# A change to a kernel

A Trainium2 kernel in raw Bass. Each change is traced through the code before it is run; then its result is given, and at the end why.

## The inputs

From the reference program:

~~~python
kernel_name = 'mk_gnn_resnorm_d4_gnn_r32_f1be43'
~~~

The reference program's inputs, by name, type and shape:

~~~text
x: float32 [3125, 128]
src: int32 [50000]
dst: int32 [50000]
edge_attr_128: float32 [50000, 128]
edge_weight: float32 [50000]
L0_gnn_globals_g: float32 [1, 128]
L0_gnn_W_e_k: float32 [128, 128]
L0_gnn_W_e_b: float32 [128]
L0_gnn_eps: float32 [1, 1]
L0_gnn_W1: float32 [256, 512]
L0_gnn_b1: float32 [512]
L0_gnn_W2: float32 [512, 128]
L0_gnn_b2: float32 [128]
L1_gnn_W_self0: float32 [128, 128]
L1_gnn_W_neigh0: float32 [128, 128]
L1_gnn_b0: float32 [128]
L1_gnn_W_self1: float32 [128, 128]
L1_gnn_W_neigh1: float32 [128, 128]
L1_gnn_b1: float32 [128]
L2_gnn_W: float32 [128, 128]
L2_gnn_gamma: float32 [128]
L2_gnn_beta: float32 [128]
L3_gnn_Wq: float32 [8, 128, 16]
L3_gnn_bq: float32 [8, 16]
L3_gnn_Wk: float32 [8, 128, 16]
L3_gnn_bk: float32 [8, 16]
L3_gnn_Wv: float32 [8, 128, 16]
L3_gnn_bv: float32 [8, 16]
L3_gnn_We: float32 [8, 16]
L3_gnn_Wskip: float32 [8, 128, 16]
L3_gnn_bskip: float32 [8, 16]
L3_gnn_Wo: float32 [128, 128]
L3_gnn_bo: float32 [128]
L3_gnn_gamma: float32 [128]
L3_gnn_beta: float32 [128]
~~~

## The kernel

This version passes the check below. Parts that the changes do not touch are left out, as marked.

~~~python
# ... lines 1 to 3 stand in the diff
F32 = mybir.dt.float32
I32 = mybir.dt.int32
U32 = mybir.dt.uint32
BF16 = mybir.dt.bfloat16
U16 = mybir.dt.uint16
ALU = mybir.AluOpType
ACT = mybir.ActivationFunctionType
AX = mybir.AxisListType
P = 128
D = 128
N, E = 3125, 50000
NT = -(-N // P)
NP = NT * P
TB = 7
NB = 56
ET = TB * NB
EP = ET * P
BW = TB * P
TK = 4
TP = ET // TK
H, HD = 8, 16
QW = D + H
MW = D + 2 * H
RW = MW + H
SW = MW + H + 1
ES = 4
KS = 8
RS = 2
BANK = 512
PT = BANK // MW
TM = TB // PT * PT
NS = 5
BIG = 1.0e30
WB = 16
BLOCKS = NP // WB
HB = BLOCKS // 2
ITEMS = ET + BLOCKS - 1
# ... lines 41 to 60 stand in the diff
    deepest = max(lag for lag, _ in sections)
    assert deepest <= slots and count % slots == 0
    for step in range(head * slots):
        for lag, do in sections:
            if step >= lag:
# ... lines 66 to 70 left out
    for step in range(count, count + deepest):
# ... lines 72 to 74 left out
class Products:
    def __init__(self, sem, stage, slots, names):
        self.slots = slots
        self.of = {name: sem(f"{stage}_{name}") for name in (names + " held").split()}
    def credit(self, eng):
        for s in self.of.values():
            eng.sem_inc(s, self.slots)
    def __getitem__(self, name):
        return self.of[name]
    def ready(self, eng, name, n):
        eng.wait_ge(self.of[name], n + (1 + self.slots))
    def hold(self, eng):
        eng.sem_inc(self.of["held"], 1)
    def free(self, eng, name, n, slots=None):
        eng.wait_ge(self.of[name], n + (1 + self.slots - (slots or self.slots)))
# ... lines 90 to 96 left out
    def ready(self, eng, name, n):
        eng.wait_ge(self.of[name], n + 1)
    def free(self, eng, name, n, slots):
        if n >= slots:
            eng.wait_ge(self.of[name], n - slots + 1)
def in_steps(first, end, sections):
    for step in range(first, end + max(lag for lag, _ in sections)):
        for lag, do in sections:
            if first <= step - lag < end:
                do(step - lag)
def gnn_kernel(nc, xp, srccol, dstcol, dstflat, dsthead, lasthead, headtail, wcol, edgesT, wmat, wrow, wbc, gvec, out):
    ctx = ExitStack()
    with ctx:
        def sb(name, shape, dt=F32):
            return ctx.enter_context(nc.sbuf_tensor(name, shape, dt))
        stage_sems = []
        gathered = [nc.alloc_semaphore(f"gathered{s}") for s in range(KS)]
        before = [0] * KS
# ... lines 115 to 133 left out
        def dram(name, shape, dt=F32):
            return nc.dram_tensor(name, shape, dt, kind="Internal").ap()
        tab = [dram("table0", [NP, D])]
        cnt = dram("edge_counts", [NT, P, NT * P], U16)
# ... lines 138 to 149 left out
        ident = sb("ident", [P, P])
        ones = sb("ones", [P, P])
        iota = sb("iota", [P, P])
# ... lines 153 to 172 left out
        def prepare():
            with ExitStack() as st:
# ... lines 175 to 178 left out
                loaded, made, done, stored = sem("prep_loaded"), sem("prep_made"), sem("prep_done"), sem("prep_stored")
# ... lines 180 to 183 left out
                key = st.enter_context(nc.sbuf_tensor("prep_key", [TP, TK], F32))
                base = st.enter_context(nc.sbuf_tensor("prep_base", [P, NT], F32))
                with nc.Block() as block:
                    @block.sync
                    def _(sp):
# ... lines 189 to 199 left out
                        sp.wait_ge(stored, 16 * 3)
                        sp.wait_ge(loaded, 16 * 5)
                    @block.scalar
                    def _(act):
# ... lines 204 to 207 left out
                        act.dma_start(sums_att[EP:EP + P, :], zero[:, :]).then_inc(stored, 16)
                    @block.gpsimd
                    def _(pool):
# ... lines 211 to 219 left out
                        pool.affine_select(out=ident[:, :], in_=ones[:, :], compare_op=ALU.is_equal, fill=0.0,
                                           base=0, pattern=[[-1, P]], channel_multiplier=1).then_inc(made, 1)
                        pool.affine_select(out=tri[:, :], in_=ones[:, :], compare_op=ALU.is_ge, fill=0.0,
                                           base=0, pattern=[[1, P]], channel_multiplier=-1).then_inc(made, 1)
                        pool.affine_select(out=rowmask[:, :], in_=ones[:, 0:NT], compare_op=ALU.is_ge, fill=0.0,
                                           base=N - 1, pattern=[[-P, NT]], channel_multiplier=-1).then_inc(made, 1)
                    @block.vector
                    def _(dve):
# ... lines 228 to 231 left out
                        for part, x_ready, sum_ready in zip(parts, x_in, summed):
                            dve.wait_ge(x_ready, 16)
                            dve.tensor_tensor(xb[:, part, :], x_now[:, part, :],
                                              bc[:, B_EB:B_EB + 1, :].broadcast_to([P, part.stop - part.start, D]), ALU.add).then_inc(sum_ready, 1)
                        dve.wait_ge(loaded, 16 * 5)
                        dve.wait_ge(made, 8)
                        dve.tensor_tensor(same[:, :], ht[:, :, 0], ht[:, :, 1], ALU.is_equal).then_inc(made, 1)
                        dve.wait_ge(made, 9)
                        dve.scalar_tensor_tensor(key[:, :], ht[:, :, 0], 1.0, same[:, :], ALU.add, ALU.mult).then_inc(made, 1)
# ... lines 241 to 264 left out
        def degrees(stage, deg, with_rows):
            with ExitStack() as st:
                def tmp(name, dt=F32):
                    return st.enter_context(nc.sbuf_tensor(f"{stage}_{name}", [P, NT], dt))
                step, summed, clipped, rooted = sem(f"{stage}_step"), sem(f"{stage}_summed"), sem(f"{stage}_clipped"), sem(f"{stage}_rooted")
# ... lines 270 to 272 left out
                with nc.Block() as block:
# ... lines 274 to 287 left out
                    def _(dve):
                        n = [0]
                        def after(ins):
                            n[0] += 1
                            ins.then_inc(step, 1)
                            dve.wait_ge(step, n[0])
# ... lines 294 to 316 left out
            return buf[:, bass.ds(n, 1)]
        def tile_of(buf, n):
            return buf[:, bass.ds(n, 1), :].rearrange("p j f -> p (j f)")
        def front():
            with ExitStack() as outer:
# ... lines 322 to 332 stand in the diff
                end_stage()
                front_edges(f)
        def fetch(pool, f, n):
            for t in range(TF):
                at = n * TF + t
                pool.indirect_dma_start(f.ring[:, n % RB, t, 0:D], None, tab[0][:, :],
# ... lines 339 to 346 stand in the diff
                dst_f, src_t = tmp("dst_f", [NF, TF, P]), tmp("src_t", [NF, TF, P], I32)
                bits = tmp("bits", [NF, 3, TF, P], I32)
                tables = tmp("tables", [NF, 3, TF, P])
                last, last_node = tmp("last", [NF, TF]), tmp("last_node", [NF, 1])
                node_bits = tmp("node_bits", [NF, 1], I32)
                done_by, node_by = tmp("done_by", [NF, TF, BLOCKS]), tmp("node_by", [NF, NT])
                begun, node_begun = tmp("begun", [HB, 2, ITEMS]), tmp("node_begun", [NT, FI])
                end_col, end_node, end_all = tmp("end_col", [HB, 2]), tmp("end_node", [NT, 1]), tmp("end_all", [1, BLOCKS])
                blocks, at_tile, elsewhere = tmp("blocks", [P, ITEMS]), tmp("at_tile", [NF, ITEMS]), tmp("elsewhere", [P, ITEMS])
# ... lines 356 to 362 stand in the diff
                slot, over, wait_n, adds = tmp("slot", [1, FI]), tmp("over", [1, FI]), tmp("wait_n", [1, FI], I32), tmp("adds", [1, FI], I32)
                split = [slice(0, BANK), slice(BANK, ITEMS)]
                ps_end, ps_t, ps_n = bank("end"), bank("turned"), bank("node")
                ps_a, ps_b = bank("a", 2), bank("b", 2)
                dst_in, counted, dv, pe_s = sem("ft_dst_in"), sem("ft_counted"), sem("ft_dve"), sem("ft_pe")
                at, pe_at = {}, {name: k + 1 for k, name in enumerate("turned node_ends ends node_items items node_keys lo code place".split())}
                with nc.Block() as block:
# ... lines 370 to 372 left out
                    @block.gpsimd
                    def _(pool):
                        pool.iota(count[:, :], [[1, ITEMS]], base=0, channel_multiplier=0,
                                  allow_small_or_imprecise_dtypes=True).then_inc(counted, 1)
                        pool.iota(part[:, :], [[1, 1]], base=0, channel_multiplier=1,
# ... lines 378 to 384 stand in the diff
                        nc.scalar.activation(h_now[:, :, :], x_now[:, :, :], ACT.Copy, scale=one_eps[:, :])
                    @block.vector
                    def _(dve):
                        n = [0]
                        def after(ins, name=None):
                            n[0] += 1
                            ins.then_inc(dv, 1)
                            dve.wait_ge(dv, n[0])
                            if name:
                                at[name] = n[0]
# ... lines 395 to 410 left out
                        product("node_ends")
                        dve.scalar_tensor_tensor(f.free_at[:, :], ps_n[0:1, 2 * NT:2 * NT + NF], 1.0, count[0:1, 0:NF], ALU.add, ALU.add)
                        after(dve.tensor_scalar(end_node[:, :], ps_n[0:NT, NT:NT + 1], float(NF - 1), None, ALU.min))
                        after(dve.tensor_tensor(end_node[:, :], end_node[:, :], part[0:NT, :], ALU.add))
                        after(dve.tensor_scalar(node_begun[:, :], count[0:NT, 0:FI], end_node[:, :], None, ALU.is_gt), "node_begun")
# ... lines 416 to 422 stand in the diff
                        after(begins, "begun")
                        after(dve.tensor_scalar(ends_high[:, :], ends[:, 1::2], 16, None, ALU.logical_shift_left))
                        after(dve.tensor_tensor(f.end_words[:, :], ends_high[:, :], ends[:, 0::2], ALU.bitwise_or))
                        product("turned")
                        after(dve.tensor_copy(src_t[:, :, :], ps_t[0:NF, 0:TF * P].rearrange("n (t e) -> n t e", e=P)))
# ... lines 428 to 435 left out
                        product("items")
                        after(dve.tensor_copy(blocks[:, :], ps_a[:, 0:ITEMS]))
                        after(dve.tensor_tensor(at_tile[:, :], count[0:NF, :], blocks[0:NF, :], ALU.subtract))
                        for k in range(TF):
# ... lines 440 to 445 stand in the diff
                        after(dve.tensor_copy(turn[:, 0:ITEMS], blocks[0:1, :]))
                        after(dve.tensor_copy(bank_of[:, :], turn[:, :]))
                        after(dve.tensor_scalar(bank_of[:, :], bank_of[:, :], 7, None, ALU.bitwise_and))
                        after(dve.tensor_tensor(weight[:, :, :], weight[:, :, :], bank_of[:, :].rearrange("o (g k) -> o g k", k=IG), ALU.mult))
# ... lines 450 to 461 left out
                        after(dve.tensor_tensor(f.take_words[:, :], wait_n[:, :], adds[:, :], ALU.bitwise_or))
                        after(dve.tensor_scalar(adds[:, :], nodes[0:1, :], float(RW1), None, ALU.mult))
                        after(dve.tensor_scalar(wait_n[:, 0:FI // 2], adds[:, 1::2], 16, None, ALU.logical_shift_left))
                        after(dve.tensor_tensor(f.add_words[:, :], wait_n[:, 0:FI // 2], adds[:, 0::2], ALU.bitwise_or))
                        product("node_keys")
# ... lines 467 to 476 stand in the diff
                        for k in range(TF):
                            turned = nc.tensor.transpose(ps_t[0:NF, k * P:(k + 1) * P], src_f[:, k::TF], ident[:, :])
                        turned.then_inc(pe_s, 1)
                        pe.wait_ge(dv, at["node_by"])
                        nc.tensor.matmul(ps_n[0:NT, NT:NT + 1], node_by[:, :], ones[0:NF, 0:1], start=True, stop=True)
                        nc.tensor.transpose(ps_n[0:1, 2 * NT:2 * NT + NF], last_node[:, :], ident[0:NF, 0:NF]).then_inc(pe_s, 1)
                        pe.wait_ge(dv, at["done_by"])
# ... lines 484 to 490 left out
                        pe.wait_ge(dv, at["node_begun"])
                        nc.tensor.matmul(ps_n[:, 256:256 + FI], ones[0:NT, :], node_begun[:, :], start=True, stop=True).then_inc(pe_s, 1)
                        pe.wait_ge(dv, at["begun"])
# ... lines 494 to 497 left out
                        pe.wait_ge(dv, at["chosen_n"])
# ... lines 499 to 501 left out
                        pe.wait_ge(dv, at["chosen"])
                        for a, ps in ((0, ps_a), (1, ps_b), (2, ps_a)):
                            if a == 2:
                                pe.wait_ge(dv, at["lo_out"])
# ... lines 506 to 509 left out
        def front_edges(f):
            with ExitStack() as st:
                def tensor(name, shape, dt=F32):
                    return st.enter_context(nc.sbuf_tensor(f"fe_{name}", shape, dt))
                c = Counts(sem, "fe", "hot item moved taken pre least expd squared ln sig msg hot_n item_n add_n")
                landed = [sem(f"fe_landed{s}") for s in range(ER)]
                stored = [sem(f"fe_stored{s}") for s in range(2)]
                ready, cleared, begun = sem("fe_ready"), sem("fe_cleared"), sem("fe_begun")
                ring, released = f.ring, sem("fe_released")
                edge = [tensor(f"edge{s}", [P, TF * P]) for s in range(ER)]
# ... lines 520 to 522 left out
                def left(s):
                    return space[:, s * (P // 2):(s + 1) * (P // 2)].bitcast(BF16)
                def right(s):
                    return space[:, IS * P // 2 + s * (NW // 2):IS * P // 2 + (s + 1) * (NW // 2)].bitcast(BF16)
# ... lines 527 to 529 left out
                seen_at = after_hot + NW // 2 + NW
                def seen(s):
                    return space[:, seen_at + (1 - s) * (NP // 2):seen_at + (2 - s) * (NP // 2)].bitcast(U16).rearrange("p (a e) -> p a e", e=P)
                def hot_n(s):
                    return space[:, s * TF * P:(s + 1) * TF * P].rearrange("p (t e) -> p t e", e=P)
# ... lines 535 to 544 stand in the diff
                    @block.sync
                    def _(sp):
                        sp.sem_inc(c["taken"], 8)
                        for n in range(RB, NF):
                            sp.wait_ge(c["item_n"], sp.value_load(f.free_at[0:1, n - RB:n - RB + 1], min_val=1, max_val=FI))
# ... lines 550 to 556 stand in the diff
                            pool.sem_inc(begun, 1)
                            fetch(pool, f, n)
# ... lines 559 to 636 stand in the diff
                        dve.memset(none, 0.0).then_inc(ready, 1)
                        dve.tensor_copy(numbers[:, 0:P], iota[:, :])
                        for k in range(1, -(-NW // P)):
                            width = min(P, NW - k * P)
                            last = dve.tensor_scalar(numbers[:, k * P:k * P + width], iota[:, 0:width], float(k * P), None, ALU.add)
                        last.then_inc(ready, 1)
                        for k in range(8):
                            dve.memset(ps[:, k * BANK:(k + 1) * BANK], 0.0).then_inc(cleared, 1)
                        dve.memset(acc[:, :, :], 0.0)
                        dve.wait_ge(ready, 3)
                        def hot(n, s):
                            dve.tensor_scalar(right(s), numbers, f.key[:, bass.ds(n, 1)], None, ALU.is_equal)
# ... lines 649 to 691 stand in the diff
        def nodes_layer0():
            with ExitStack() as st:
                def ring(name, shape, dt=F32, slots=NS):
                    return [st.enter_context(nc.sbuf_tensor(f"n0_{name}{s}", shape, dt)) for s in range(slots)]
                def banks(name):
                    return [st.enter_context(nc.psum_tensor(f"n0_{name}{s}", [P, BANK], F32)) for s in range(2)]
# ... lines 698 to 701 left out
                with nc.Block() as block:
                    @block.tensor
                    def _(pe):
                        def turn(n):
                            c.free(pe, "ht", n, 2)
                            nc.tensor.transpose(ps_t[n % 2][:, 0:P], h_now[:, n, :], ident[:, :]).then_inc(c["tr"], 1)
# ... lines 708 to 756 left out
        def dense_layers():
            with ExitStack() as st:
                def ring(name, shape, dt=F32, slots=1):
                    return [st.enter_context(nc.sbuf_tensor(f"dl_{name}{s}", shape, dt)) for s in range(slots)]
                def banks(name):
                    return [st.enter_context(nc.psum_tensor(f"dl_{name}{s}", [P, BANK], F32)) for s in range(2)]
                c = Counts(sem, "dl", "af agg an tr at mm h deg total sq root floor inv res stat var std rstd norm scaled spread rows")
                landed = [sem(f"dl_landed{s}") for s in range(AS)]
# ... lines 765 to 772 left out
                part, rec = ring("part", [P, NT])[0], ring("rec", [P, NT])[0]
                ps_a, ps_t, ps_h = banks("psa"), banks("pst"), banks("psh")
# ... lines 775 to 779 left out
                with nc.Block() as block:
                    @block.sync
                    def _(sp):
                        for m in range(3 * NT):
                            c.free(sp, "af", m, AS)
                            sp.dma_start(au[m % AS][:, :, :], cnt[m % NT].rearrange("p (a e) -> p a e", e=P)).then_inc(landed[m % AS], 16)
# ... lines 786 to 792 left out
                    def _(pool):
                        pool.memset(zero[:, :], 0.0).then_inc(zeroed, 1)
                        for m in range(3 * NT):
                            pool.wait_ge(landed[m % AS], (m // AS + 1) * 16)
# ... lines 797 to 801 left out
                    def _(pe):
                        for q, cols_q in enumerate(quads):
# ... lines 804 to 806 left out
                            last.then_inc(c["spread"], 1)
# ... lines 808 to 820 left out
                        def turn(m):
# ... lines 822 to 847 left out
                    def _(act):
# ... lines 849 to 862 left out
                        def square(m, j):
                            c.ready(act, "h", m)
                            c.free(act, "root", j, NS)
                            nc.scalar.activation(sq[j % NS][:, :], h[m % NS][:, :], ACT.Square, accum_out=nrm[j % NS][:, 0:1]).then_inc(c["sq"], 1)
# ... lines 867 to 887 left out
                            dve.tensor_copy(rin_row[:, cols_q], ps_h[q % 2][:, 0:cols_q.stop - cols_q.start]).then_inc(c["rows"], 1)
# ... lines 889 to 938 left out
        MINE = NT * 3 // 4
# ... lines 940 to 974 left out
        def batch_norm():
            with ExitStack() as st:
# ... lines 977 to 983 left out
                def part(a, lo, hi):
# ... lines 985 to 989 left out
                with nc.Block() as block:
# ... lines 991 to 997 left out
                    def _(pool):
                        lo, hi = MINE, NT
# ... lines 1000 to 1058 left out
        def project():
            with ExitStack() as st:
                def ring(name, shape, dt=F32, slots=NS):
                    return [st.enter_context(nc.sbuf_tensor(f"n3_{name}{s}", shape, dt)) for s in range(slots)]
                c = Products(sem, "n3", NS, "idx xs tr at mm q kv skip qe qw rows_free")
                stored = [sem(f"n3_stored{s}") for s in range(NS)]
                first_in, first_u, first_out = sem("n3_first_in"), sem("n3_first_u"), sem("n3_first_out")
                idx, xs, xT = ring("idx", [P, 1], U32), ring("xs", [P, D]), ring("xT", [P, P])
                q, kv, prod = ring("q", [P, QW]), ring("kv", [P, 2 * D]), ring("prod", [P, D])
# ... lines 1068 to 1072 left out
                ps_t = st.enter_context(nc.psum_tensor("n3_pst", [P, 512], F32))
                ps = [st.enter_context(nc.psum_tensor(f"n3_ps{s}", [P, 512], F32)) for s in range(NS)]
                with nc.Block() as block:
# ... lines 1076 to 1112 left out
                    def _(pe):
                        def turn(n, s, r):
# ... lines 1115 to 1156 left out
        def edges_attention():
            with ExitStack() as st:
                def ring(name, shape, dt=F32, slots=ES):
# ... lines 1160 to 1162 left out
                landed = [sem(f"e4_landed{s}") for s in range(KS)]
                stored = [sem(f"e4_stored{s}") for s in range(KS)]
# ... lines 1165 to 1168 left out
                prod = ring("prod", [P, TB, D], slots=1)[0]
                red, wq, al = ring("red", [P, HR]), ring("wq", [P, HR]), ring("al", [P, HR])
                fs, bs, dif = ring("fs", [HR, P]), ring("bs", [HR, P]), ring("dif", [P, HR])
                msg = ring("msg", [P, TB, MW], slots=RS)
                ps_q, ps_p = (st.enter_context(nc.psum_tensor(f"e4_{k}", [P, 3 * BANK], F32)) for k in "qp")
                ps_a, ps_m = (st.enter_context(nc.psum_tensor(f"e4_{k}", [P, BANK], F32)) for k in "am")
                def in_bank(ps, t, width):
                    at = t // PT * BANK + t % PT * width
# ... lines 1177 to 1195 left out
                with nc.Block() as block:
                    @block.sync
                    def _(sp):
                        c.credit(sp)
                        def load(n, s, r):
                            c.free(sp, "mask", n, 2)
                            c.hold(sp)
                            sp.dma_start(drow[s][:, :, :].rearrange("p t e -> p (t e)"),
                                         dstflat[bass.ds(n * BW + 1, BW)].partition_broadcast(P)).then_inc(landed[s], 16)
                            c.free(sp, "fq", n, RS)
                            c.hold(sp)
                            sp.dma_start(qs[s][:, :, :], flat_rows(q_starts, n)).then_inc(landed[s], 16)
                            c.free(sp, "brk", n, ES)
                            c.hold(sp)
                            sp.dma_start(dh[s][:, :], dsthead[bass.ds(n * HR, HR), :]).then_inc(landed[s], 16)
# ... lines 1211 to 1224 left out
                    def _(pe):
# ... lines 1226 to 1233 left out
                        def turn(n, s, r):
# ... lines 1235 to 1237 left out
                            nc.tensor.transpose(ps_a[0:HR, 0:P], al[s][:, :], ident[:, :]).then_inc(c["at"], 1)
# ... lines 1239 to 1253 left out
                    def _(act):
                        def exp(n, s, r):
                            c.ready(act, "dif", n)
                            c.free(act, "p", n, RS)
                            nc.scalar.activation(msg[s][:, :, D:D + H], heads(dif[s][:, :]), ACT.Exp).then_inc(c["ex"], 1)
# ... lines 1259 to 1270 left out
                    def _(dve):
                        def message(n, s, r):
                            c.ready(dve, "ex", n)
                            dve.tensor_tensor(msg[s][:, :, D + H:MW], msg[s][:, :, D:D + H], weights(n), ALU.mult).then_inc(c["exw"], 1)
                            c.free(dve, "p", n, RS)
                            dve.tensor_tensor(msg[s][:, :, 0:D].rearrange("p t (h d) -> p t h d", d=HD),
                                              kv[s][:, :, D:2 * D].rearrange("p t (h d) -> p t h d", d=HD),
                                              msg[s][:, :, D:D + H].unsqueeze(3).broadcast_to([P, TB, H, HD]), ALU.mult).then_inc(c["exv"], 1)
# ... lines 1279 to 1306 left out
                            dve.tensor_tensor(prod[:, TM, :], one(ps_q, QW, 0, D), kv[s][:, TM, 0:D], ALU.mult).then_inc(c["prod"], 1)
# ... lines 1308 to 1316 left out
        def join_tails(scaled):
            with ExitStack() as st:
                def tmp(name, shape, dt=F32):
                    return st.enter_context(nc.sbuf_tensor(f"j_{name}", shape, dt))
# ... lines 1321 to 1352 left out
                        def after(ins):
                            n[0] += 1
                            ins.then_inc(dv, 1)
                            dve.wait_ge(dv, n[0])
# ... lines 1357 to 1385 left out
        def nodes_attention(scaled, att):
            with ExitStack() as st:
                def ring(name, shape, dt=F32, slots=NS):
                    return [st.enter_context(nc.sbuf_tensor(f"n4_{name}{s}", shape, dt)) for s in range(slots)]
# ... lines 1390 to 1574 left out
    flat = np.full((EP + 2,), -1, np.int32)
# ... lines 1576 to 1578 left out
    edges = np.zeros((D, EP), f4)
    edges[:, :E] = a["edge_attr_128"].T
    first, last = dst[0::P], dst[P - 1::P]
    after = [np.append(v[1:], np.int32(-1)) for v in (first, last)]
# ... lines 1583 to 1592 left out
    rows = [a["L0_gnn_b2"], a["L1_gnn_b0"], a["L1_gnn_b1"]] + [a["L3_gnn_bo"]]
# ... lines 1594 to 1612 left out
~~~

## The check

Each version is built for the chip and then run in the instruction-level simulator with its race detector on. The run must end, and the outputs must be finite and agree with the reference within bounds. A version can fail by a data race, a semaphore race, a deadlock, NaN or inf, wrong values, a read of memory that it has not written, or a refusal by the build. The simulator fills memory that was never written with NaN and refuses most reads of bytes that still belong to an earlier tile.

## Change 1, to the kernel above

~~~diff
--- before.py
+++ after.py
@@ -1,3 +1,4 @@
+import math
 import concourse.bass as bass
 from concourse import mybir
 from contextlib import ExitStack
@@ -41,20 +42,26 @@
 IS = 8
 IG = 8
 IGS = -(-ITEMS // IG)
+HOT = 4
 NW = NT * WB
 TF = 4
 NF = ET // TF
 FI = NF + NT - 1
-SB = 7
-RB = 42
+STEPS = IGS * IG
+EARLY = 7
+SB = 4
+U = 4
+RB = 48
 RW1 = D + 4
-ER = 3
+ER = 4
 PR = 4
 UR = 4
-NH = 3
-AHEAD = 3
+NH = 4
+SR = 2
+LAG_MSG = 2
 LAG_ADD = 2
 SPACE = 5920
+PRIMED = 48
 AS = 3
 assert TM == TB - 1 and NB % KS == 0 and KS % ES == 0 and NT % NS == 0 and EP >= E and ET == TK * TP
 def pipelined(eng, count, slots, sections, head=1):
@@ -322,11 +329,11 @@
                 def held(name, shape, dt=F32):
                     return outer.enter_context(nc.sbuf_tensor(f"fr_{name}", shape, dt))
                 f = Front()
-                f.key, f.lo = held("key", [P, ITEMS]), held("lo", [P, ITEMS])
+                f.key, f.lo = held("key", [P, STEPS]), held("lo", [P, STEPS])
                 f.bank_words, f.end_words = held("bank_words", [1, IGS], I32), held("end_words", [1, BLOCKS // 2], I32)
                 f.node_key = held("node_key", [P, FI, TF])
                 f.take_words, f.add_words = held("take_words", [1, FI], I32), held("add_words", [1, FI // 2], I32)
-                f.free_at = held("free_at", [1, NF], I32)
+                f.free_at, f.ring_at = held("free_at", [1, NF], I32), held("ring_at", [1, 3 * RB // U], I32)
                 f.ring = held("ring", [P, RB, TF, RW1])
                 f.fetched_in = [nc.alloc_semaphore(f"fr_fetched_in{s}") for s in range(SB)]
                 front_tables(f)
@@ -339,8 +346,16 @@
                                         bass.IndirectOffsetOnAxis(ap=src_i[:, at:at + 1].bitcast(U32), axis=0)).then_inc(f.fetched_in[n % SB], 16)
         def front_tables(f):
             with ExitStack() as st:
+                spare = f.ring[:, EARLY:RB, :, :].rearrange("p n t f -> p (n t f)")
+                used = [0]
                 def tmp(name, shape, dt=F32):
-                    return st.enter_context(nc.sbuf_tensor(f"ft_{name}", shape, dt))
+                    size = math.prod(shape[1:])
+                    part = spare[0:shape[0], used[0]:used[0] + size]
+                    used[0] += -(-size // 8) * 8
+                    assert used[0] <= (RB - EARLY) * TF * RW1
+                    part = part if dt == F32 else part.bitcast(dt)
+                    names = "abc"[:len(shape) - 1]
+                    return part if len(shape) == 2 else part.rearrange(f"p ({' '.join(names)}) -> p {' '.join(names)}", **dict(zip(names, shape[1:])))
                 def bank(name, n=1):
                     return st.enter_context(nc.psum_tensor(f"ft_{name}", [P, n * BANK], F32))
                 dst_t, src_f = tmp("dst_t", [NF, TF, P], I32), tmp("src_f", [P, ET])
@@ -356,7 +371,7 @@
                 chosen, number = tmp("chosen", [NF, TF, ITEMS]), tmp("number", [NF, TF])
                 nodes, at_block, chosen_n = tmp("nodes", [P, FI]), tmp("at_block", [NF, FI]), tmp("chosen_n", [NF, FI])
                 count, part = tmp("count", [P, ITEMS]), tmp("part", [P, 1])
-                turn, bank_of = tmp("turn", [1, IGS * IG]), tmp("bank_of", [1, IGS * IG], I32)
+                turn, bank_of = tmp("turn", [1, STEPS]), tmp("bank_of", [1, STEPS], I32)
                 weight, packed = tmp("weight", [1, IGS, IG]), tmp("packed", [1, IGS])
                 word, high = tmp("word", [1, IGS], I32), tmp("high", [1, IGS], I32)
                 ends, ends_high = tmp("ends", [1, BLOCKS], I32), tmp("ends_high", [1, BLOCKS // 2], I32)
@@ -378,7 +393,10 @@
                                   allow_small_or_imprecise_dtypes=True).then_inc(counted, 1)
                         pool.iota(number[:, :], [[1, TF]], base=0, channel_multiplier=TF,
                                   allow_small_or_imprecise_dtypes=True).then_inc(counted, 1)
-                        for n in range(SB):
+                        pool.iota(f.ring_at[:, :], [[0, 3], [U * TF * RW1, RB // U]], base=0, channel_multiplier=0)
+                        for n in range(EARLY):
+                            if n >= SB:
+                                pool.wait_ge(f.fetched_in[n % SB], n // SB * 16 * TF)
                             fetch(pool, f, n)
                     @block.scalar
                     def _(act):
@@ -416,7 +434,8 @@
                         product("ends")
                         dve.tensor_scalar(end_all[:, :], ps_end[0:1, 0:BLOCKS], float(ET - 1), None, ALU.min)
                         after(dve.tensor_scalar(end_col[:, :], ps_end[0:HB, BLOCKS:BLOCKS + 2], float(ET - 1), None, ALU.min))
-                        dve.scalar_tensor_tensor(ends[:, :], end_all[:, :], 1.0, count[0:1, 0:BLOCKS], ALU.add, ALU.add)
+                        after(dve.scalar_tensor_tensor(ends[:, :], end_all[:, :], 1.0, count[0:1, 0:BLOCKS], ALU.add, ALU.add))
+                        after(dve.memset(ends[:, BLOCKS - 1:BLOCKS], STEPS))
                         after(dve.scalar_tensor_tensor(end_col[:, :], count[0:HB, 0:2 * HB:HB], part[0:HB, :], end_col[:, :], ALU.add, ALU.add))
                         for c in range(2):
                             begins = dve.tensor_scalar(begun[:, c, :], count[0:HB, :], end_col[:, c:c + 1], None, ALU.is_gt)
@@ -440,6 +459,8 @@
                             choice = dve.tensor_scalar(chosen[:, k, :], at_tile[:, :], number[:, k:k + 1], None, ALU.is_equal)
                         after(choice, "chosen")
                         dve.memset(turn[:, :], float(BLOCKS - 1))
+                        dve.memset(f.key[:, ITEMS:STEPS], 4096.0)
+                        dve.memset(f.lo[:, ITEMS:STEPS], 0.0)
                         for k in range(IG):
                             last_set = dve.memset(weight[:, :, k], float(8 ** k))
                         after(last_set)
@@ -467,10 +488,10 @@
                         dve.scalar_tensor_tensor(f.node_key[:, :, :].rearrange("p i t -> p t i"), nodes[:, :].unsqueeze(1).broadcast_to([P, TF, FI]), -float(P),
                                                  ps_t[:, 0:TF * FI].rearrange("p (t i) -> p t i", i=FI), ALU.mult, ALU.add)
                         product("lo")
-                        after(dve.tensor_copy(f.lo[:, :], ps_a[:, 0:ITEMS]), "lo_out")
+                        after(dve.tensor_copy(f.lo[:, 0:ITEMS], ps_a[:, 0:ITEMS]), "lo_out")
                         product("place")
                         after(dve.tensor_tensor(elsewhere[:, :], ps_a[:, 0:ITEMS], blocks[:, :], ALU.not_equal))
-                        after(dve.scalar_tensor_tensor(f.key[:, :], elsewhere[:, :], 4096.0, ps_b[:, 0:ITEMS], ALU.mult, ALU.add))
+                        after(dve.scalar_tensor_tensor(f.key[:, 0:ITEMS], elsewhere[:, :], 4096.0, ps_b[:, 0:ITEMS], ALU.mult, ALU.add))
                     @block.tensor
                     def _(pe):
                         pe.wait_ge(dv, at["src_f"])
@@ -535,10 +556,12 @@
                 def u(s):
                     return space[:, (NH + s) * TF * P:(NH + s + 1) * TF * P]
                 assert (NH + UR) * TF * P <= seen_at + NP // 2 and seen_at + NP <= SPACE
+                flat_ring = ring[:, :, :, :].rearrange("p n t f -> p (n t f)")
+                BLOCK = TF * RW1
                 def bank_of(n):
                     return ps[:, n % PR * BANK:(n % PR + 1) * BANK]
                 def sum_of(i):
-                    at = (PR + i % 3) * BANK
+                    at = (PR + i % SR) * BANK
                     return ps[:, at:at + D + 1]
                 iota_ps = ps[:, 7 * BANK:7 * BANK + P]
                 with nc.Block() as block:
@@ -550,7 +573,8 @@
                             sp.sem_inc(released, 1)
                     @block.gpsimd
                     def _(pool):
-                        for n in range(SB, NF):
+                        pool.wait_ge(c["item"], PRIMED)
+                        for n in range(EARLY, NF):
                             if n >= RB:
                                 pool.wait_ge(released, n - RB + 1)
                             pool.wait_ge(f.fetched_in[n % SB], n // SB * 16 * TF)
@@ -559,78 +583,128 @@
                     @block.tensor
                     def _(pe):
                         pe.wait_ge(cleared, 8)
-                        for g in range(IGS):
-                            word = pe.value_load(f.bank_words[0:1, g:g + 1])
-                            pe.wait_ge(c["taken"], nc.s_assert_within((word >> 24) & 255, 1, BLOCKS))
-                            for k in range(min(IG, ITEMS - g * IG)):
-                                n = g * IG + k
-                                c.ready(pe, "hot", n)
-                                at = ((word >> (3 * k)) & 7) * BANK
-                                nc.tensor.matmul(ps[:, bass.ds(at, NW)], left(n % IS), right(n % IS),
-                                                 start=False, stop=True, skip_group_check=True).then_inc(c["item"], 1)
-                        def pre(n):
-                            pe.wait_ge(f.fetched_in[n % SB], (n // SB + 1) * 16 * TF)
-                            c.free(pe, "msg", n, PR)
-                            nc.tensor.matmul(bank_of(n), ident[:, :], ring[:, n % RB, :, 0:D], start=True, stop=True)
-                            pe.wait_ge(landed[n % ER], (n // ER + 1) * 16)
+                        with pe.Fori(0, STEPS // (2 * IG)) as r:
+                            for h in range(2):
+                                word = pe.value_load(f.bank_words[0:1, bass.ds(r * 2 + h, 1)])
+                                pe.wait_ge(c["taken"], nc.s_assert_within((word >> 24) & 255, 1, BLOCKS))
+                                for k in range(IG):
+                                    n = h * IG + k
+                                    if k % HOT == 0:
+                                        pe.wait_ge(c["hot"], r * (2 * IG) + (n + HOT))
+                                    at = ((word >> (3 * k)) & 7) * BANK
+                                    nc.tensor.matmul(ps[:, bass.ds(at, NW)], left(n % IS), right(n % IS),
+                                                     start=False, stop=True, skip_group_check=True).then_inc(c["item"], 1)
+                        def blend(n, block):
+                            nc.tensor.matmul(bank_of(n), ident[:, :], block, start=True, stop=True)
+                        def edges(n):
                             for t in range(TF):
                                 last = nc.tensor.matmul(bank_of(n)[:, t * P:(t + 1) * P], edge[n % ER][:, t * P:(t + 1) * P], wm[:, W_E, :],
                                                         start=False, stop=True, skip_group_check=True)
                             last.then_inc(c["pre"], 1)
+                        def pre(n):
+                            pe.wait_ge(f.fetched_in[n % SB], (n // SB + 1) * 16 * TF)
+                            c.free(pe, "msg", n, PR)
+                            blend(n, ring[:, n % RB, :, 0:D])
+                            pe.wait_ge(landed[n % ER], (n // ER + 1) * 16)
+                            edges(n)
+                        def sum_up(i, word):
+                            at = nc.s_assert_within(word & 0x7fff, 0, (RB - 1) * BLOCK)
+                            for t in range(TF):
+                                last = nc.tensor.matmul(sum_of(i), hot_n(i % NH)[:, t, :], flat_ring[:, bass.ds(at + t * RW1, D + 1)], start=(t == 0), stop=(t == TF - 1))
+                            last.then_inc(c["item_n"], 1)
                         def item(i):
                             word = pe.value_load(f.take_words[0:1, i:i + 1])
                             c.ready(pe, "hot_n", i)
-                            c.free(pe, "add_n", i, 3)
+                            c.free(pe, "add_n", i, SR)
                             pe.wait_ge(c["msg"], nc.s_assert_within((word >> 16) & 127, 1, NF))
-                            at = nc.s_assert_within(word & 0x7fff, 0, (RB - 1) * TF * RW1)
-                            flat = ring[:, :, :, :].rearrange("p n t f -> p (n t f)")
-                            for t in range(TF):
-                                last = nc.tensor.matmul(sum_of(i), hot_n(i % NH)[:, t, :], flat[:, bass.ds(at + t * RW1, D + 1)], start=(t == 0), stop=(t == TF - 1))
-                            last.then_inc(c["item_n"], 1)
+                            sum_up(i, word)
                         pe.wait_ge(c["taken"], 8 + BLOCKS)
-                        for n in range(AHEAD):
+                        for n in range(PR):
                             pre(n)
-                        for i in range(FI):
+                        for i in range(U):
                             item(i)
-                            if i + AHEAD < NF:
-                                pre(i + AHEAD)
+                            pre(i + PR)
+                        with pe.Fori(1, (NF - PR) // U) as r:
+                            ring_at = nc.s_assert_within(pe.value_load(f.ring_at[0:1, bass.ds(r + 1, 1)]), 0, (RB - U) * BLOCK)
+                            for k in range(U):
+                                word = pe.value_load(f.take_words[0:1, bass.ds(r * U + k, 1)])
+                                pe.wait_ge(c["hot_n"], r * U + (k + 1))
+                                pe.wait_ge(c["add_n"], r * U + (k + 1 - SR))
+                                pe.wait_ge(c["msg"], nc.s_assert_within((word >> 16) & 127, 1, NF))
+                                sum_up(k, word)
+                                pe.wait_ge(f.fetched_in[k], r * (16 * TF) + 2 * 16 * TF)
+                                pe.wait_ge(c["msg"], r * U + (k + 1))
+                                blend(k, flat_ring[:, bass.ds(ring_at + k * BLOCK, BLOCK)].rearrange("p (t f) -> p t f", f=RW1)[:, :, 0:D])
+                                pe.wait_ge(landed[k], r * 16 + 32)
+                                edges(k)
+                        for i in range((NF - PR) // U * U, FI):
+                            item(i)
+                            if i + PR < NF:
+                                pre(i + PR)
                     @block.scalar
                     def _(act):
                         act.wait_ge(ready, 3)
                         for n in range(ER):
                             act.dma_start(edge[n][:, :], edgesT[:, n * TF * P:(n + 1) * TF * P]).then_inc(landed[n], 16)
-                        for j in range(NT):
-                            if j >= 2:
-                                act.wait_ge(stored[j % 2], j // 2 * 16)
+                        for h in range(2):
+                            act.sem_inc(stored[h], 16)
+                        def rows(j, h):
+                            act.wait_ge(stored[h], j * 8 + 16 - 8 * h)
                             for k in range(8):
-                                b = 8 * j + k
                                 if k % 2 == 0:
-                                    word = act.value_load(f.end_words[0:1, b // 2:b // 2 + 1])
-                                end = nc.s_assert_within(word & 0xffff if k % 2 == 0 else (word >> 16) & 0xffff, 1, ITEMS)
+                                    word = act.value_load(f.end_words[0:1, bass.ds(j * 4 + k // 2, 1)])
+                                end = nc.s_assert_within(word & 0xffff if k % 2 == 0 else (word >> 16) & 0xffff, 1, STEPS)
                                 act.wait_ge(c["item"], end)
-                                nc.scalar.activation(seen(j % 2)[:, :, k * WB:(k + 1) * WB],
+                                nc.scalar.activation(seen(h)[:, :, k * WB:(k + 1) * WB],
                                                      ps[:, k * BANK:k * BANK + NW].rearrange("p (a e) -> p a e", e=WB), ACT.Copy).then_inc(c["moved"], 1)
-                                c.ready(act, "moved", b)
+                                act.wait_ge(c["moved"], j * 8 + (k + 1))
                                 nc.scalar.activation(ps[:, k * BANK:k * BANK + NW], none, ACT.Copy).then_inc(c["taken"], 1)
-                            act.dma_start(cnt[j].rearrange("p (a e) -> p a e", e=P), seen(j % 2)).then_inc(stored[j % 2], 16)
+                            act.dma_start(cnt[bass.ds(j, 1)].rearrange("o p (a e) -> p (o a) e", e=P), seen(h)).then_inc(stored[h], 16)
+                        with act.Fori(0, NT // 2) as r:
+                            for h in range(2):
+                                rows(r * 2 + h, h)
+                        rows(NT - 1, 0)
                         act.preload_act_table_set("natural_log_exp_and_others")
                         def exp(n):
-                            c.ready(act, "least", n)
                             nc.scalar.activation(u(n % UR), u(n % UR), ACT.Exp).then_inc(c["expd"], 1)
                         def square(n):
-                            c.ready(act, "expd", n)
                             nc.scalar.activation(u(n % UR), u(n % UR), ACT.Square, bias=ones[:, 0:1]).then_inc(c["squared"], 1)
                         def log(n):
-                            c.ready(act, "squared", n)
                             nc.scalar.activation(u(n % UR), u(n % UR), ACT.Ln, bias=ones[:, 0:1]).then_inc(c["ln"], 1)
                         def sig(n):
-                            c.ready(act, "ln", n)
                             nc.scalar.activation(u(n % UR), u(n % UR), ACT.Exp, scale=-1.0).then_inc(c["sig"], 1)
-                        def load(n):
+                        def step(n):
                             if n + ER < NF:
                                 c.ready(act, "pre", n)
                                 act.dma_start(edge[n % ER][:, :], edgesT[:, (n + ER) * TF * P:(n + ER + 1) * TF * P]).then_inc(landed[n % ER], 16)
-                        in_steps(0, NF, [(0, load), (0, exp), (1, log), (0, square), (1, sig)])
+                            if n < NF:
+                                c.ready(act, "least", n)
+                                exp(n)
+                            if n > 0:
+                                c.ready(act, "squared", n - 1)
+                                log(n - 1)
+                            if n < NF:
+                                c.ready(act, "expd", n)
+                                square(n)
+                            if n > 0:
+                                c.ready(act, "ln", n - 1)
+                                sig(n - 1)
+                        for n in range(U):
+                            step(n)
+                        with act.Fori(1, (NF - ER) // U) as r:
+                            for k in range(U):
+                                act.wait_ge(c["pre"], r * U + (k + 1))
+                                act.dma_start(edge[k][:, :], edgesT[:, bass.ds(r * (U * TF * P) + (k + ER) * TF * P, TF * P)]).then_inc(landed[k], 16)
+                                act.wait_ge(c["least"], r * U + (k + 1))
+                                exp(k)
+                                act.wait_ge(c["squared"], r * U + k)
+                                log(k + U - 1)
+                                act.wait_ge(c["expd"], r * U + (k + 1))
+                                square(k)
+                                act.wait_ge(c["ln"], r * U + k)
+                                sig(k + U - 1)
+                        for n in range((NF - ER) // U * U, NF + 1):
+                            step(n)
                     @block.vector
                     def _(dve):
                         dve.memset(ring[:, :, :, D:RW1], 1.0).then_inc(ready, 1)
@@ -649,43 +723,69 @@
                             dve.tensor_scalar(left(s), numbers[:, 0:P], f.lo[:, bass.ds(n, 1)], None, ALU.is_equal).then_inc(c["hot"], 1)
                         for n in range(IS):
                             hot(n, n)
-                        with dve.Fori(1, ITEMS // IS) as r:
+                        with dve.Fori(1, STEPS // IS) as r:
                             for k in range(IS):
                                 dve.wait_ge(c["item"], r * IS + (k + 1 - IS))
                                 hot(r * IS + k, k)
-                        for n in range(ITEMS // IS * IS, ITEMS):
-                            c.free(dve, "item", n, IS)
-                            hot(n, n % IS)
-                        dve.wait_ge(c["item"], ITEMS)
+                        dve.wait_ge(c["item"], STEPS)
                         dve.wait_ge(c["taken"], 8 + BLOCKS)
-                        dve.wait_ge(stored[1], NT // 2 * 16)
+                        dve.wait_ge(stored[1], NT // 2 * 16 + 16)
                         dve.tensor_copy(iota_ps, iota[:, :]).then_inc(ready, 1)
                         dve.wait_ge(ready, 4)
-                        def spread(i):
-                            c.free(dve, "item_n", i, NH)
-                            dve.tensor_tensor(hot_n(i % NH), iota_ps.unsqueeze(1).broadcast_to([P, TF, P]),
-                                              f.node_key[:, i, :].unsqueeze(2).broadcast_to([P, TF, P]), ALU.is_equal).then_inc(c["hot_n"], 1)
-                        def least(n):
-                            if n < NF:
-                                c.ready(dve, "pre", n)
-                                c.free(dve, "msg", n, UR)
-                                dve.tensor_scalar(u(n % UR), bank_of(n), 20.0, None, ALU.min).then_inc(c["least"], 1)
-                        def message(n):
-                            if n < NF:
-                                c.ready(dve, "sig", n)
-                                dve.scalar_tensor_tensor(ring[:, n % RB, :, 0:D], u(n % UR).rearrange("p (t f) -> p t f", f=D), -0.5,
-                                                         bank_of(n).rearrange("p (t f) -> p t f", f=D), ALU.add, ALU.mult).then_inc(c["msg"], 1)
-                        words = {}
-                        def add(i):
-                            c.ready(dve, "item_n", i)
-                            if i % 2 == 0:
-                                words[0] = dve.value_load(f.add_words[0:1, i // 2:i // 2 + 1])
-                            at = nc.s_assert_within(words[0] & 0xffff if i % 2 == 0 else (words[0] >> 16) & 0xffff, 0, (NT - 1) * RW1)
-                            if i > 0:
-                                c.ready(dve, "add_n", i - 1)
+                        def spread(i, s):
+                            dve.tensor_tensor(hot_n(s), iota_ps.unsqueeze(1).broadcast_to([P, TF, P]),
+                                              f.node_key[:, bass.ds(i, 1), :].rearrange("p i t -> p (i t)").unsqueeze(2).broadcast_to([P, TF, P]),
+                                              ALU.is_equal).then_inc(c["hot_n"], 1)
+                        def least(s):
+                            dve.tensor_scalar(u(s), bank_of(s), 20.0, None, ALU.min).then_inc(c["least"], 1)
+                        def message(s, block):
+                            dve.scalar_tensor_tensor(block, u(s).rearrange("p (t f) -> p t f", f=D), -0.5,
+                                                     bank_of(s).rearrange("p (t f) -> p t f", f=D), ALU.add, ALU.mult).then_inc(c["msg"], 1)
+                        def add(i, word):
+                            at = nc.s_assert_within(word & 0xffff if i % 2 == 0 else (word >> 16) & 0xffff, 0, (NT - 1) * RW1)
                             flat = acc[:, :, :].rearrange("p j f -> p (j f)")
                             dve.tensor_tensor(flat[:, bass.ds(at, D + 1)], flat[:, bass.ds(at, D + 1)], sum_of(i), ALU.add).then_inc(c["add_n"], 1)
-                        in_steps(0, FI, [(0, spread), (2, message), (0, least), (LAG_ADD, add)])
+                        def step(i):
+                            if i < FI:
+                                c.free(dve, "item_n", i, NH)
+                                spread(i, i % NH)
+                            n = i - LAG_MSG
+                            if 0 <= n < NF:
+                                c.ready(dve, "sig", n)
+                                message(n % UR, ring[:, n % RB, :, 0:D])
+                            if i < NF:
+                                c.ready(dve, "pre", i)
+                                c.free(dve, "msg", i, UR)
+                                least(i % UR)
+                            n = i - LAG_ADD
+                            if 0 <= n < FI:
+                                if n % 2 == 0:
+                                    words[0] = dve.value_load(f.add_words[0:1, n // 2:n // 2 + 1])
+                                c.ready(dve, "item_n", n)
+                                if n > 0:
+                                    c.ready(dve, "add_n", n - 1)
+                                add(n, words[0])
+                        words = {}
+                        for i in range(U):
+                            step(i)
+                        with dve.Fori(1, NF // U) as r:
+                            ring_at = [nc.s_assert_within(dve.value_load(f.ring_at[0:1, bass.ds(r - 1 + b, 1)]), 0, (RB - U) * BLOCK) for b in range(2)]
+                            for k in range(U):
+                                dve.wait_ge(c["item_n"], r * U + (k + 1 - NH))
+                                spread(r * U + k, k)
+                                m = k + U - LAG_MSG
+                                dve.wait_ge(c["sig"], r * U + (m + 1 - U))
+                                message(m % UR, flat_ring[:, bass.ds(ring_at[m // U] + m % U * BLOCK, BLOCK)].rearrange("p (t f) -> p t f", f=RW1)[:, :, 0:D])
+                                dve.wait_ge(c["pre"], r * U + (k + 1))
+                                dve.wait_ge(c["msg"], r * U + (k + 1 - UR))
+                                least(k)
+                                if k % 2 == 0:
+                                    word = dve.value_load(f.add_words[0:1, bass.ds(r * (U // 2) + (k - LAG_ADD) // 2, 1)])
+                                dve.wait_ge(c["item_n"], r * U + (k + 1 - LAG_ADD))
+                                dve.wait_ge(c["add_n"], r * U + (k - LAG_ADD))
+                                add(k + U - LAG_ADD, word)
+                        for i in range(NF // U * U, FI + LAG_ADD):
+                            step(i)
                         c.ready(dve, "add_n", FI - 1)
                         dve.tensor_copy(deg_in[:, :], acc[:, :, D])
                         dve.scalar_tensor_tensor(h_now[:, :, :], acc[:, :, 0:D], -2.0, h_now[:, :, :], ALU.mult, ALU.add)
~~~

### Trace

1. Hunks in order.
   - Constants: STEPS = IGS*IG = 74*8 = 592 (ITEMS = 591). EARLY 7, SB 4, U 4, RB 48, ER 4, NH 4, SR 2.
   - `f.key`/`f.lo` widen to 592 columns; `f.ring_at` [1, 36] is new.
   - The `ft_` tables move into ring slots 7..47. Pool writes `ring_at` and prefetches 7 tiles.
   - `ends[199]` becomes 592, and the pad column is filled.
   - `sum_of` uses 2 banks; `flat_ring` and PRIMED are new.
   - The PE, Activation and DVE loops are rolled into `Fori`, and `stored` gets a credit of 16.

2. Does the table arena clash with the early fetches? `spare = f.ring[:, EARLY:RB...]` holds 41*528 = 21648 words. The fetches in this stage write slots 0..6, columns 0:D, so the bytes are disjoint. The largest tables are `chosen` (2364 words), `bits` and `tables` (1536 each) and `begun` (1182); the visible ones stay well below 21648, and the assert guards the rest. Every slice starts at partition 0. Slots 7 and up are next written in `front_edges`, a later Block, just as the released `ft_` tensors used to be reused there.

3. Space. The ring grows from 88704 to 101376 bytes per partition and the edges by 2048, while the separate table storage that stood beside the ring goes away. The full total cannot be formed from the printed lines.

4. `ring_at`: pattern `[[0, 3], [U * TF * RW1, RB // U]]` is 3*12 = 36 values with step 2112 and maximum 23232 = (RB-U)*528. It fits the asserted bound. Pool writes it before the Block ends; PE and DVE load it in the next Block. The output is flat with 36 elements, equal to the pattern's count.

5. Fetch semaphores. For n = 4..6, Pool waits `n // SB * 64` = 64 on `fetched_in[n % 4]`. For n = 7 the later loop waits `fetched_in[3]` >= 64, which is tile 3. Each semaphore has one tile in flight, so partial increments from two tiles cannot mix. `pool.wait_ge(c["item"], 48)` needs only the counting loop, which uses no later tile.

6. Pad item 591. `f.key` there is 4096 and `numbers` runs to 399, so `right` is all zero and the matmul adds zero. Its turn is the pre-existing fill 199, bank 7. `ends[199]` = 592 makes the last drain wait for it; the preceding write to `ends` is now wrapped in `after`, which orders the memset. PE runs 37 trips of 2 words, words 0..73. At n = 0 it waits hot >= 4, at n = 588 hot >= 592. Could the wait for four at once block? Hot item n+3 needs item count n-4, already issued. DVE `Fori(1, 74)` produces 8..591.

7. Count drain. Credit 16 on both `stored`. rows(0,0) waits 16; rows(1,1) waits 8+16-8 = 16; rows(2,0) waits 32, so DMA j=0 must finish; rows(3,1) waits 32; rows(24,0) waits 208 = 16 + 12*16. DVE waits `stored[1]` >= 208 = 16 + 12 DMAs (j = 1..23 odd).
   - The Trainium skill's DMA page says a DMA semaphore must be 0 at first DMA use. Here it starts at 16. The 16 comes from the same queue ahead of the DMA, every threshold needs all increments, and the count arithmetic stays exact. Whether a tool objects is not shown; this stays a residual risk.
   - `cnt[bass.ds(j, 1)].rearrange("o p (a e) -> p (o a) e")` merges a unit dimension, so the addressed bytes equal the old `cnt[j]` view. Whether the rearranger accepts it is unseen.

8. Overlay. `hot_n` and `u` end at 8*512 = 4096 words. From the printed parts, `seen_at` is about 512+1600+600 = 2712, so `seen(0)` begins near 4312, and the assert covers it. The final `seen(0)` store may still be in flight, but it lies above 4096. `seen(1)` is closed by the 208 wait; the hot operands by `dve.wait_ge(c["item"], STEPS)`; `none` by taken >= 208.

9. PE second phase. Prefix: pre 0..3, then items 0..3 with pre 4..7. `Fori(1, 23)`: r=1, k=0 is item 4, pre 8. Waits: hot_n 5, add_n 3 (4-2+1), fetched_in[0] 192 = (8//4+1)*64, msg 5 (8-4+1), landed[0] 48 = (8//4+1)*16. The block is `ring_at[2]` = slot 8. r=11: pre 48 uses index 12, value 0, slot 0, correct. r=22, k=3: item 91, pre 95. Tail: items 92..121, pre 96 and 97. All tiles are covered once.

10. Activation phase. Steps 0..3, then r = 1..22 covers 4..91, then 92..98. At n=4: pre 5, edge tile 8 from column 1*2048+4*512 = 4096 = 8*512; least 5, squared 4, log on u(3), expd 5, ln 4. Tail loads at n = 92 and 93 fetch tiles 96 and 97; step 98 does log and sig of 97.

11. DVE phase. `Fori(1, 24)` covers i = 4..95. At i=4: spread needs item_n 1; m=2, sig 3, u(2), `ring_at[0]`+2*528 = slot 2; pre 5, msg 1; add word index 2+(-1) = 1 for n=2, item_n 3, add_n 2, parity and bank 0. At i=6: m=4, b=1, slot 4. At r=13: n=50 for k=2 gives index 13, value 2112, slot 4, plus offset 0; tile 52 would be slot 4. Check of that line: r=13, k=2 is i=54, n=52, so slot 4 is right and n=50 was a slip. The tail 96..123 ends with add 121.

12. Can the three queues wait in a circle? Message n runs in DVE step n+2 and needs sig n from Activation step n+1, which needs least n+1 from DVE step n+1. Item n needs message of a tile <= n, spread n, and add n-2 (DVE step n). Pre n+4 follows item n; least n+4 comes at step n+4. Nothing points forward. At the ring, fetch n needs tile n-48 used up: its last item is at most n-48+24, issued before pre n.

13. PSUM. Sums use banks 4 and 5; item i waits for add i-2. Messages use banks 0..3, rewritten after message n-4. `iota_ps` is bank 7 and no matmul writes it in this phase. The address field peaks at 47*528 = 24816, under 0x7fff; the hidden wrap computation must handle two wraps, as 97//42 = 2 did already.

14. Forecast: it should pass. The riskiest accesses are the dynamic ring slots, closed by `ring_at` together with the sig/msg/item_n waits, and the `seen(1)` overlay, closed by the 208 wait. A builder refusal of the merged unit axis or the space sum is the main remaining doubt.

Verdict before the run: it passes the check (chance of passing: 77 in 100).

### Result

The version passed the check. It also gave the right result on a Trainium2 chip.

## Why change 1 passed

A near version failed with a data race:

~~~text
RaceCondition: Single-core race (core 0)
WRITE(fr_ring) without proper synchronization with prior op WRITE(fr_ring) which is DVE instruction #29, but this WRITE is only synchronized with DVE instructions through #28.
Prior Instruction I-276 : DVE TensorScalarPtr wait:S[ft_dve]>=10 out=[dt.int32@fr_ring_set+18232:[[25344, 1], [1, 200]]] in=[dt.float32@fr_ring_set+10880:[[25344, 1], [1, 200]], 1, dt.float32@fr_ring_set+15616:[[25344, 1], [1, 200]]] op0=AluOpType.add reverse0=False op1=AluOpType.add reverse1=False apply_transpose=False is_tensor_scalar_addr=False is_scalar_tensor_tensor=True is_tensor_tensor_scan=False negate_second_output=False 
[cut]
~~~

From that version to this one:

~~~diff
--- before.py
+++ after.py
@@ -435,6 +435,5 @@
                         dve.tensor_scalar(end_all[:, :], ps_end[0:1, 0:BLOCKS], float(ET - 1), None, ALU.min)
                         after(dve.tensor_scalar(end_col[:, :], ps_end[0:HB, BLOCKS:BLOCKS + 2], float(ET - 1), None, ALU.min))
-                        dve.scalar_tensor_tensor(ends[:, :], end_all[:, :], 1.0, count[0:1, 0:BLOCKS], ALU.add, ALU.add)
-                        dve.wait_ge(dv, n[0])
+                        after(dve.scalar_tensor_tensor(ends[:, :], end_all[:, :], 1.0, count[0:1, 0:BLOCKS], ALU.add, ALU.add))
                         after(dve.memset(ends[:, BLOCKS - 1:BLOCKS], STEPS))
                         after(dve.scalar_tensor_tensor(end_col[:, :], count[0:HB, 0:2 * HB:HB], part[0:HB, :], end_col[:, :], ALU.add, ALU.add))
~~~

The easiest break is the new pair of writes to `ends`. `dve.scalar_tensor_tensor(ends[:, :], ...)` writes 200 words, and `dve.memset(ends[:, BLOCKS - 1:BLOCKS], STEPS)` then overwrites word 199 on the same engine. If the first write landed last, the padded count 592 would be lost.

The guard is the `after(...)` around the first write. It attaches `ins.then_inc(dv, 1)` to the write, then waits for `dv` to reach the raised `n[0]`.

The near version kept a wait, `dve.wait_ge(dv, n[0])`, but gave the write no increment. That wait names a count already met by the `end_col` instruction, so it covers nothing new. The message fits: the prior write is DVE instruction #29, an int32 `[1, 200]` output with op0 and op1 add, and the later write is synchronized "only ... through #28". The second instruction is cut off; it is likely the memset.

The rule behind the message: an earlier DVE write must be covered by a wait or an explicit drain before an overlapping DVE write. What the near version does on a chip was not run.

In the passing version the rolled loops' waits also recount correctly, for example `fetched_in[0]` at 192 and `landed[0]` at 48 for tile 8.

The trace in hindsight. The forecast was right. Step 6 decided it: it saw that wrapping the write to `ends` in `after` orders the memset, though the closing step named the ring slots and the `seen(1)` overlay as riskier.

Step 11 holds one false phrase, "n=50 for k=2": with r=13 and k=2, i is 54 and n is 52, in slot 4. The step corrects it itself. The other numbers recount.

The result settles the doubts on the space sum (step 3), on `stored` starting at 16 and on the merged unit axis (step 7). Step 8 guessed `after_hot`, whose definition is left out; the printed assert carries the bound. Steps 12 and 13 rest on left-out lines that build the `take_words` fields.

To carry over. When a change adds a second DVE write over part of a buffer just written on DVE, check that the first write, or a later DVE compute instruction ahead of the wait, increments the semaphore and that the wait between them uses the raised count (or that an explicit drain stands there); a wait on a count already met orders nothing new.
